# A change to a kernel

A Trainium2 kernel in raw Bass. Each change is traced through the code before it is run; then its result is given, and at the end why.

## The inputs

The reference program's inputs, by name, type and shape:

~~~text
L0_attn_a_x: float32 [8, 512, 256]
L0_attn_a_w_qkv: float32 [768, 256]
L0_attn_a_w_proj: float32 [256, 256]
L0_attn_a_b_proj: float32 [256]
L0_attn_a_rpe_q_table: float32 [16, 16, 63]
L0_attn_a_rpe_k_table: float32 [16, 16, 63]
L0_attn_a_rpe_v_table: float32 [16, 63, 16]
L0_attn_b_wq: float32 [1024, 256]
L0_attn_b_wk: float32 [1024, 256]
L0_attn_b_wv: float32 [1024, 256]
L0_attn_b_wo: float32 [256, 1024]
L0_attn_b_q_gamma: float32 [1024]
L0_attn_b_k_gamma: float32 [1024]
L0_ffn_gate_w: float32 [16, 256]
L0_ffn_Wg: float32 [16, 1024, 256]
L0_ffn_Wu: float32 [16, 1024, 256]
L0_ffn_Wd: float32 [16, 256, 1024]
L0_ffn_Sg: float32 [512, 256]
L0_ffn_Su: float32 [512, 256]
L0_ffn_Sd: float32 [256, 512]
~~~

## The kernel

This version passes the check below. Parts that the changes do not touch are left out, as marked.

~~~python
from contextlib import ExitStack, contextmanager
import numpy as np
import concourse.bass as bass
from concourse import mybir
F32 = mybir.dt.float32
F32R = mybir.dt.float32r
I32 = mybir.dt.int32
ACT = mybir.ActivationFunctionType
ALU = mybir.AluOpType
AX = mybir.AxisListType
ds = bass.ds
P = 128
B, T, C = 8, 512, 256
NT = T // P
KC = C // P
# ... lines 16 to 28 left out
BC = BH * BD
WINDOW = 128
RMS_EPS = 1e-6
B_SCALE = BD ** -0.5
E = 16
CAP = B * T * 2 // E
CT = CAP // P
I_E = 4 * C
I_S = 2 * C
class Chain:
    def __init__(self, engine, sem, start=0):
        self.engine, self.sem, self.start, self.n = engine, sem, start, 0
    def link(self, instruction):
        instruction.then_inc(self.sem, 1)
        self.n += 1
        self.engine.wait_ge(self.sem, self.start + self.n)
    def mark(self, instruction):
        instruction.then_inc(self.sem, 1)
        self.n += 1
    def settle(self):
        self.engine.wait_ge(self.sem, self.start + self.n)
def hold(engine, sem, value, held):
    engine.wait_ge(sem, value)
    engine.sem_inc(held, 1)
class Store:
# ... lines 54 to 56 left out
    def sb(self, name, shape, dt=F32):
        return self.ctx.enter_context(self.nc.sbuf_tensor(f"{self.tag}_{name}", shape, dt))
    def ps(self, name, shape):
        return self.ctx.enter_context(self.nc.psum_tensor(f"{self.tag}_{name}", shape, F32))
    def sem(self, name):
        self.sems.append(self.ctx.enter_context(self.nc.semaphore(f"{self.tag}_{name}")))
        return self.sems[-1]
    @contextmanager
    def programs(self):
        with self.nc.Block() as block:
            yield block
        with self.nc.Block() as ending:
            @ending.gpsimd
            def _(pool):
# ... lines 71 to 79 left out
def norm_stage(nc, tag, ident_d, x_d, xnT_d, attn=None, x1_d=None, xn_d=None, gate=None, scores=None):
    with ExitStack() as ctx:
# ... lines 82 to 93 left out
        x_in = [s.sem(f"x_in{p}") for p in range(2)]
        chain = s.sem("chain")
        held = s.sem("held")
# ... lines 97 to 100 left out
        xT_ready = s.sem("xT_ready")
# ... lines 102 to 134 left out
        def _(sp):
# ... lines 136 to 141 left out
            def load(n, p):
                sp.dma_start(x[:, p, :, :], by_token(x_d, n)).then_inc(x_in[p], 16)
                if attn:
                    sp.dma_start(o[:, p, :, :], by_token(o_d, n)).then_inc(x_in[p], 16)
# ... lines 146 to 186 left out
        def _(pe):
            pe.wait_ge(const_in, 16 * n_const)
            def first(i, p):
# ... lines 190 to 192 left out
                pe.wait_ge(x_in[p], 16 * n_load * i + 16 * n_load)
# ... lines 194 to 205 left out
            def transpose(i, p):
# ... lines 207 to 209 left out
                for k in range(KC):
                    for t in range(NT):
                        last = nc.tensor.transpose(ps_xT[k][:, t * P:(t + 1) * P], xn[:, p, t, k * P:(k + 1) * P], ident[:, :])
                    last.then_inc(xT_ready, 1)
# ... lines 214 to 236 left out
        def _(act):
            act.sem_inc(xnT_ready, KC)
            def first(i, p):
                n = 2 * i + p
                if attn:
                    for k in range(KC):
                        act.wait_ge(oT_ready, KC * n + k + 1)
                        nc.scalar.copy(oT[:, k, :], ps_oT[k][:, :]).then_inc(oT_copied, 1)
            def copy(i, p):
                n = 2 * i + p
                act.wait_ge(xnT_out[p], 16 * i + 16)
                for k in range(KC):
                    act.wait_ge(xT_ready, KC * n + k + 1)
                    nc.scalar.copy(xnT[:, p, k, :], ps_xT[k][:, :]).then_inc(xnT_ready, 1)
# ... lines 251 to 266 left out
        def _(pool):
# ... lines 268 to 273 left out
        def _(dve):
            FIRST = 2 * NT + (3 if attn else 0)
            SECOND = 3 if gate is not None else 0
            if attn:
                dve.sem_inc(y_taken, 1)
                dve.wait_ge(const_in, 16 * n_const)
            if gate is not None:
                dve.sem_inc(shifted, 1)
            def first(i, p, ch, start=False):
                n = 2 * i + p
                dve.wait_ge(x_in[p], 16 * n_load * i + 16 * n_load)
                if attn:
# ... lines 286 to 291 left out
                    dve.sem_inc(y_taken, 1)
# ... lines 293 to 295 left out
                dve.sem_inc(held, 1)
# ... lines 297 to 299 left out
                nc.vector.tensor_scalar(var[:, :, :], mv[:, :, 1:2], LN_EPS, None, ALU.add).then_inc(mv_ready, 1)
# ... lines 301 to 308 left out
            def second(i, p, ch):
# ... lines 310 to 314 left out
                nc.vector.tensor_tensor(sm[:, :, :], ps_l[:, :, :], mx[:, :, :].to_broadcast([P, NT, E]), ALU.subtract).then_inc(shifted, 1)
# ... lines 316 to 320 left out
            def step(i, p):
                ch = Chain(dve, chain, FIRST + (FIRST + SECOND) * (2 * i + p))
                first(i + p, 1 - p, ch)
                second(i, p, ch)
                assert ch.n == FIRST + SECOND
# ... lines 326 to 331 left out
def route_stage(nc, tag, const, scores, st, thr, slot_token, slot_weight):
    with ExitStack() as ctx:
        s = Store(nc, ctx, tag)
        ident = s.sb("ident", [P, P])
        same = s.sb("same", [P, P])
        before = s.sb("before", [P, P])
# ... lines 338 to 345 left out
        parts = s.sb("parts", [P, 2, T])
        partsT = s.sb("partsT", [P, 2, NT, P])
        count = s.sb("count", [P, 1])
# ... lines 349 to 351 left out
        part = s.sb("part", [P, 3, NT * B, E])
# ... lines 353 to 356 left out
        ps_c = s.ps("ps_c", [P, 1])
# ... lines 358 to 360 left out
        chain = s.sem("chain")
        counted = s.sem("counted")
        summed = s.sem("summed")
# ... lines 364 to 371 left out
        def _(sp):
            for tile, dram in ((ident, "ident"), (same, "same"), (before, "before"), (iota, "iota"), (token, "token")):
                sp.dma_start(tile[:, :], const[dram]).then_inc(const_in, 16)
        @block.tensor
        def _(pe):
            pe.wait_ge(const_in, 16 * 5)
            for r in range(3):
                pe.wait_ge(counted, r + 1)
                table = same if r == 0 else before
                nc.tensor.matmul(ps_c[:, :], table[:, :], count[:, :], start=True, stop=True).then_inc(summed, 1)
# ... lines 382 to 399 left out
        def _(dve):
            ch = Chain(dve, chain)
            rounds = [0]
            def total(count_of, op, scalar):
                nc.vector.tensor_scalar(work[:, :], count_of, scalar, None, op, op1=ALU.add, accum_out=count[:, :]).then_inc(counted, 1)
                rounds[0] += 1
                dve.wait_ge(summed, rounds[0])
# ... lines 407 to 413 left out
            ch.link(nc.vector.tensor_tensor_scan(pos[:, :], ones[:, :], equal[:, :], offset[:, :], ALU.mult, ALU.add))
            ch.link(nc.vector.scalar_tensor_tensor(equal[:, :], pos[:, :], need[:, :], equal[:, :], ALU.is_le, ALU.mult))
            ch.link(nc.vector.scalar_tensor_tensor(sel[:, :], st[:, :], thr[:, :], equal[:, :], ALU.is_gt, ALU.add))
            total(sel[:, :], ALU.mult, 1.0)
            ch.link(nc.vector.tensor_copy(offset[:, :], ps_c[:, :]))
            ch.link(nc.vector.tensor_tensor_scan(pos[:, :], ones[:, :], sel[:, :], offset[:, :], ALU.mult, ALU.add))
            ch.link(nc.vector.tensor_tensor(pos[:, :], pos[:, :], sel[:, :], ALU.mult))
            ch.link(nc.vector.tensor_scalar(pos[:, :], pos[:, :], -1.0, None, ALU.add))
# ... lines 422 to 424 left out
            nc.vector.tensor_copy(parts[:, :, :], posi[:, :, :]).then_inc(parts_ready, 1)
# ... lines 426 to 430 left out
            ch.link(nc.vector.tensor_tensor(hit[:, :, :], slot_tile.unsqueeze(2).to_broadcast([P, NT * P, CT]),
                                            iota[:, 0:CT].unsqueeze(1).to_broadcast([P, NT * P, CT]), ALU.is_equal))
            sc = scores[:, :, :, :].rearrange("p t b e -> p (t b e)")
            flat = lambda k: part[:, k, :, :].rearrange("p m e -> p (m e)")
            ch.mark(nc.vector.tensor_copy(part[:, 0, :, :], token[:, :].unsqueeze(2).to_broadcast([P, NT * B, E])))
            ch.link(nc.vector.tensor_single_scalar(flat(1).bitcast(I32), sc.bitcast(I32), HIGH_BITS, ALU.bitwise_and))
            ch.link(nc.vector.tensor_tensor(flat(2), sc, flat(1), ALU.subtract))
            def one_hot(e, q):
                low = partsT[:, 1, :, :].rearrange("p t (b e) -> p (t b) e", e=E)[:, :, ds(e, 1)]
                mine = hit[:, :, :].rearrange("p (m e) c -> p m e c", e=E)[:, :, ds(e, 1), :].rearrange("p m a c -> p m (a c)")
                for k in range(3):
                    nc.vector.tensor_tensor(value[:, q, :, k, :], mine, part[:, k, :, ds(e, 1)].to_broadcast([P, NT * B, CT]), ALU.mult).then_inc(value_ready, 1)
# ... lines 443 to 445 left out
            def take(e, q):
                dve.wait_ge(found_ready, e + 1)
                nc.vector.tensor_copy(found[:, ds(e, 1), :].rearrange("p a s -> p (a s)"), ps_f[q][:, :]).then_inc(taken, 1)
            dve.sem_inc(taken, 2)
            one_hot(0, 0)
            one_hot(1, 1)
            with nc.vector.Fori(0, E // 2 - 1) as i:
# ... lines 453 to 460 left out
            nc.vector.tensor_tensor(slot_weight[:, :, :], slot_weight[:, :, :], ps_s[:, :, 2, :], ALU.add)
BITS = [1 << k for k in range(30, -1, -1)] + [0]
def threshold_dve(nc, dve, ch, n, t, summed, counted):
    st, thr, bits, cand, got, work, count, ps_c = t
    dve.wait_ge(summed, (len(BITS) if n is None else n) + 1)
    ch.link(nc.vector.tensor_scalar(got[:, :], ps_c[:, :], CAP - 0.5, cand[:, :], ALU.is_ge, ALU.mult))
    ch.link(nc.vector.tensor_tensor(thr[:, :], thr[:, :], got[:, :], ALU.max))
    if n is not None:
        ch.link(nc.vector.tensor_tensor(cand[:, :].bitcast(I32), thr[:, :].bitcast(I32), bits[:, ds(n, 1)], ALU.bitwise_or))
        nc.vector.tensor_scalar(work[:, :], st[:, :], cand[:, :], None, ALU.is_ge, op1=ALU.add, accum_out=count[:, :]).then_inc(counted, 1)
def threshold_pe(nc, pe, n, same, count, ps_c, counted, summed):
    pe.wait_ge(counted, n + 1)
    nc.tensor.matmul(ps_c[:, :], same[:, :], count[:, :], start=True, stop=True).then_inc(summed, 1)
def split_piece(nc, ch, masked, x, high, rest):
    ch.link(nc.vector.tensor_single_scalar(masked.bitcast(I32), x.bitcast(I32), HIGH_BITS, ALU.bitwise_and))
# ... lines 476 to 520 stand in the diff
        ident = s.sb("ident", [P, P])
        same = s.sb("same", [P, P])
        bits = s.sb("bits", [P, len(BITS)], I32)
        cand = s.sb("cand", [P, 1])
        got = s.sb("got", [P, 1])
# ... lines 526 to 535 stand in the diff
        table_in = s.sem("table_in")
        st_ready = s.sem("st_ready")
        counted = s.sem("counted")
        summed = s.sem("summed")
        w_in = s.sem("w_in")
# ... lines 541 to 575 stand in the diff
            store(B // 2 - 1, 0, False)
            store(B // 2 - 1, 1, False)
            for p in range(2):
                sp.wait_ge(y_out[p], 16 * (B // 2))
        @block.tensor
        def _(pe):
            pe.wait_ge(table_in, 16 * 3)
# ... lines 583 to 611 stand in the diff
            dve.wait_ge(table_in, 16 * 3)
# ... lines 613 to 711 stand in the diff
                nc.gpsimd.tensor_copy(index[:, q, :], slot_token[:, ds(e, 1), :].rearrange("p a c -> p (a c)")).then_inc(index_ready, 1)
                hold(pool, index_ready, e + 1, held)
                for t in range(CT):
                    nc.gpsimd.indirect_dma_start(xg[:, q, t, :], None, rows_xn, bass.IndirectOffsetOnAxis(index[:, q, t:t + 1], 0),
                                                 bounds_check=B * T - 1).then_inc(gathered[q], 16)
            def step(i, q, more, first=False):
                e = 2 * i + q
                if not first or q:
                    hold(pool, added[1 - q], DONE * (i + q), held)
                if more:
# ... lines 722 to 728 stand in the diff
            step(0, 0, True, first=True)
            step(0, 1, True, first=True)
            with nc.gpsimd.Fori(1, E // 2 - 1) as i:
                step(i, 0, True)
                step(i, 1, True)
            step(E // 2 - 1, 0, True)
            step(E // 2 - 1, 1, False)
            for q in range(2):
                pool.wait_ge(added[q], DONE * (E // 2))
        @block.tensor
# ... lines 739 to 825 stand in the diff
        place = sum(x[0] != "scores" for x in order[:order.index(("scores", k))]) + lag
        out.insert(min(place, len(order) - len(lags)) + k, ("scores", k))
    return out
WINDOW_ORDER = [
    ("out_T", 0), ("scores", 0), ("out_T", 1), ("scores", 1), ("out", 0), ("probs_T", 0), ("probs_T", 1), ("q", 0),
    ("scores", 2), ("q", 1), ("values", 0), ("probs_T", 2), ("values", 1), ("probs_T", 3), ("k", 0),
    ("scores", 3), ("k", 1), ("values", 2), ("probs_T", 4), ("v", 0), ("values", 3), ("q_T", 0), ("probs_T", 5),
    ("q_T", 1), ("values", 4), ("probs_T", 6), ("values", 5), ("k_T", 0), ("probs_T", 7), ("values", 6), ("k_T", 1),
# ... lines 834 to 838 left out
def window_stage(nc, tag, const, x_d, xnT_d, wqT_d, wkT_d, wvT_d, woT_d, gamma_d, bias_d, y_d):
    CH = BC // P
    HALVES = 2
    HW = BC // HALVES
    with ExitStack() as ctx:
        s = Store(nc, ctx, tag)
        ident = s.sb("ident", [P, P])
        wT = {kind: [s.sb(f"w{kind}_{part}", [P, KC, BC], F32R) for part in ("high", "rest")] for kind in ("q", "k", "v")}
        woT = s.sb("woT", [P, CH, C])
# ... lines 848 to 850 left out
        xT = s.sb("xT", [P, 2, KC, P])
        xs = [s.sb(f"x_{part}", [P, 2, KC, P], F32R) for part in ("high", "rest")]
        masked = s.sb("masked", [P, HW])
        x = s.sb("x", [P, 2, C])
        raw = s.sb("raw", [P, 2, BC])
# ... lines 856 to 874 left out
        ps_s = [[s.ps(f"ps_s{q}{r}", [P, 2, 2 * P]) for r in range(2)] for q in range(2)]
        ps_p = [s.ps(f"ps_p{q}", [P, 2, 2, P]) for q in range(2)]
        ps_o = s.ps("ps_o", [P, HW])
        ps_w = s.ps("ps_w", [P, HW])
        w_in = {kind: s.sem(f"w_in_{kind}") for kind in ("q", "k", "v")}
        early_in = s.sem("early_in")
        late_in = s.sem("late_in")
        xT_in = [s.sem(f"xT_in{p}") for p in range(2)]
        x_in = [s.sem(f"x_in{p}") for p in range(2)]
        y_out = [s.sem(f"y_out{p}") for p in range(2)]
        chain = s.sem("chain")
        held = s.sem("held")
        half_set = s.sem("half_set")
        w_split = s.sem("w_split")
        x_split = s.sem("x_split")
# ... lines 890 to 907 left out
        def steps(b, t, first, last, order=WINDOW_ORDER):
# ... lines 909 to 927 left out
        def section_number(b, t, kind, k):
            early = isinstance(b, int) and b == 0 and t < 2
# ... lines 930 to 945 left out
        def _(sp):
            def load_xT(b, t):
                sp.dma_start(xT[:, t % 2, :, :], xnT_d[ds(b, 1)].rearrange("a p k t -> p (a k) t")[:, :, t * P:(t + 1) * P]).then_inc(xT_in[t % 2], 16)
# ... lines 949 to 953 left out
            def unit(b, t, first, last):
# ... lines 955 to 962 left out
                sp.dma_start(x[:, t % 2, :], tokens(x_d, b, t)).then_inc(x_in[t % 2], 16)
            load_xT(0, 0)
            for tile, dram, sem in ((w_whole["q"], wqT_d, w_in["q"]), (ident, const["ident"], early_in), (gamma, gamma_d, early_in),
                                    (w_whole["k"], wkT_d, w_in["k"]), (w_whole["v"], wvT_d, w_in["v"]), (bias, bias_d, late_in), (woT, woT_d, late_in)):
                sp.dma_start(tile[tuple(slice(None) for _ in tile.shape)], dram).then_inc(sem, 16)
# ... lines 968 to 974 left out
        def _(pe):
            pe.sem_inc(transposed, 2)
            pe.sem_inc(valued, 2)
            pe.wait_ge(early_in, 16 * 2)
            def section(kind, k, n, b, t):
# ... lines 980 to 982 left out
                if kind in ("q", "k", "v"):
                    if kind == "q" and k == 0:
                        pe.wait_ge(x_split, w + 1)
                    if k == 0:
                        pe.wait_ge(w_split, 1 + ("q", "k", "v").index(kind))
                    terms = [(c, x_part, w_part) for c in range(KC) for x_part, w_part in ((1, 0), (0, 0), (0, 1))]
# ... lines 989 to 991 left out
                elif kind in ("q_T", "k_T"):
                    which = 0 if kind == "q_T" else 1
                    pe.wait_ge(normed_ready, 2 * w + which + 3)
# ... lines 995 to 1049 left out
        def _(act):
            act.sem_inc(exped, 4)
            def section(kind, k, n, b, t):
# ... lines 1053 to 1055 left out
                if kind in ("q", "k"):
                    which = 0 if kind == "q" else 1
                    nc.scalar.activation(square[:, :], ps_w[:, :], ACT.Square, accum_out=ss[:, which, k:k + 1]).then_inc(squared, 1)
                    return
                by_chunk = ps_w[:, :].rearrange("p (c t) -> p c t", t=P)
                if kind == "v":
                    copy = nc.scalar.copy(v[:, t, k * HW:(k + 1) * HW], ps_w[:, :])
                elif kind == "q_T":
                    copy = nc.scalar.copy(qT[:, t % 2, 4 * k:4 * k + 4, :], by_chunk)
                elif kind == "k_T":
                    copy = nc.scalar.copy(kT[:, 4 * k:4 * k + 4, t * P:(t + 1) * P], by_chunk)
                else:
                    copy = nc.scalar.copy(oT[:, 4 * k:4 * k + 4, :], by_chunk)
                copy.then_inc(emptied, 1)
# ... lines 1070 to 1091 left out
        def _(pool):
            nc.gpsimd.memset(minus_half[:, :], -0.5).then_inc(half_set, 1)
            pool.sem_inc(normed_ready, 2)
            pool.wait_ge(half_set, 1)
            with nc.gpsimd.Fori(0, NT * B) as w:
# ... lines 1097 to 1099 left out
                for i in range(2):
                    nc.gpsimd.tensor_scalar(normed[:, i, :], raw[:, i, :], rrms[:, i:i + 1], 1.0, ALU.mult, ALU.mult).then_inc(normed_ready, 1)
        @block.vector
        def _(dve):
            dve.sem_inc(biased, 8)
            dve.sem_inc(copied, 2)
            dve.sem_inc(o_taken, 1)
            LINKS = 6
            def split_x(b, t, ch):
                hold(dve, xT_in[t % 2], 16 * uses(b, t), held)
                flat = lambda x: x[:, t % 2, :, :].rearrange("p k t -> p (k t)")
                split_piece(nc, ch, masked[:, 0:KC * P], flat(xT), *[flat(part) for part in xs])
                dve.sem_inc(x_split, 1)
            def section(kind, k, n, b, t, ch):
                w = NT * b + t
                if kind in ("q", "k"):
                    which = 0 if kind == "q" else 1
                    dve.wait_ge(squared, 4 * w + 2 * which + k + 1)
# ... lines 1118 to 1120 left out
                    nc.vector.tensor_tensor(raw[:, which, half], ps_w[:, :], gamma[:, which, half], ALU.mult).then_inc(emptied, 1)
                    if kind == "k" and k == 1:
                        ch.link(nc.vector.tensor_tensor(ms[:, :], ss[:, :, 0], ss[:, :, 1], ALU.add))
                        nc.vector.tensor_scalar(ms[:, :], ms[:, :], 1.0 / BC, RMS_EPS, ALU.mult, ALU.add).then_inc(ms_ready, 1)
                elif kind == "out":
                    dve.wait_ge(x_in[t % 2], 16 * uses(b, t))
                    dve.wait_ge(filled, n + 1)
                    nc.vector.tensor_tensor(x[:, t % 2, :], x[:, t % 2, :], ps_w[:, 0:C], ALU.add).then_inc(emptied, 1)
# ... lines 1129 to 1190 left out
def relative_stage(nc, tag, const, xnT_d, wT_d, rows_d, table_d, base_d, bins_d, bins_base_d, vbase_d, scratch, o_d):
    Q, K = 0, 1
    W4 = HG * WIN
    with ExitStack() as ctx:
# ... lines 1195 to 1206 left out
        xT = s.sb("xT", [P, KC, T])
        qk = s.sb("qk", [P, 2, T])
        masked = s.sb("masked", [P, T])
        high = s.sb("high", [P, 2, T], F32R)
        rest = s.sb("rest", [P, 2, T], F32R)
# ... lines 1212 to 1246 left out
        chain = s.sem("chain")
        pool_chain = s.sem("pool_chain")
        held = s.sem("held")
        folded = s.sem("folded")
        set_up = s.sem("set_up")
        xT_in = s.sem("xT_in")
# ... lines 1253 to 1264 left out
        summed = s.sem("summed")
# ... lines 1266 to 1280 left out
        def steps(b, g, first, last, order=RELATIVE_ORDER):
# ... lines 1282 to 1312 left out
        def section_number(b, g, kind, k):
            early = isinstance(b, int) and b == 0 and g < 2
# ... lines 1315 to 1321 left out
        def _(sp):
# ... lines 1323 to 1356 left out
        def _(pe):
# ... lines 1358 to 1460 left out
        def _(act):
# ... lines 1462 to 1534 left out
        def _(pool):
# ... lines 1536 to 1557 left out
        def _(dve):
            SETUP = 3
# ... lines 1560 to 1653 left out
def hybrid_block(nc, ins, out):
    def scratch(name, shape):
        return nc.dram_tensor(name, shape, F32, kind="Internal").ap()
    with ExitStack() as ctx:
# ... lines 1658 to 1668 left out
        def mixture(tag, x, y):
            with nc.sbuf_tensor(f"{tag}_st", [P, T], F32) as st, nc.sbuf_tensor(f"{tag}_thr", [P, 1], F32) as thr:
# ... lines 1671 to 1682 left out
def constants():
# ... lines 1684 to 1707 left out
    masked = (dist > 0) | (dist < -WINDOW)
    b_bias = np.where(masked[:, None], f(-1e9 / B_SCALE), slopes[None, :, None] * dist[:, None].astype(f) / f(B_SCALE))
    same = p[:, None] % E == p[None] % E
# ... lines 1711 to 1733 left out
    last = BUCKETS - 1
# ... lines 1735 to 1789 left out
~~~

## The check

Each version is built for the chip and then run in the instruction-level simulator with its race detector on. The run must end, and the outputs must be finite and agree with the reference within bounds. A version can fail by a data race, a semaphore race, a deadlock, NaN or inf, wrong values, a read of memory that it has not written, or a refusal by the build. The simulator fills memory that was never written with NaN and refuses most reads of bytes that still belong to an earlier tile.

## Change 1, to the kernel above

~~~diff
--- before.py
+++ after.py
@@ -476,45 +476,55 @@
     ch.mark(nc.vector.tensor_copy(high, masked))
     ch.mark(nc.vector.tensor_tensor(rest, x, masked, ALU.subtract))
     ch.settle()
-def hidden_pe(nc, pe, n, hidden, x, g, u, ps_g, ps_u, gu_ready, h_ready, between=lambda j: None):
-    for j in range(hidden):
-        q = j % 2
-        pe.wait_ge(h_ready, hidden * n + j + 1)
-        for ps, w in ((ps_g[q], g), (ps_u[q], u)):
-            terms = [(k, a, b) for k in range(KC) for a, b in ((1, 0), (0, 0), (0, 1))]
-            for k, a, b in terms:
-                last = nc.tensor.matmul(ps[:, :], w[a][:, k, j * P:(j + 1) * P], x[b][:, k, :],
-                                        start=((k, a, b) == terms[0]), stop=((k, a, b) == terms[-1]))
-        last.then_inc(gu_ready, 1)
-        between(j)
-def hidden_act(nc, act, n, hidden, ps_g, gelu, gu_ready, h_ready, gelu_ready):
-    for j in range(hidden):
-        act.wait_ge(gu_ready, hidden * n + j + 1)
-        act.wait_ge(h_ready, hidden * n + j + 1)
-        nc.scalar.activation(gelu[:, j % 2, :], ps_g[j % 2][:, :], ACT.Gelu).then_inc(gelu_ready, 1)
-def hidden_dve(nc, dve, n, hidden, ps_u, gelu, hT, gelu_ready, h_ready, between=lambda j: None):
-    for j in range(hidden):
-        dve.wait_ge(gelu_ready, hidden * n + j + 1)
-        nc.vector.tensor_tensor(hT[:, j, :], gelu[:, j % 2, :], ps_u[j % 2][:, :], ALU.mult).then_inc(h_ready, 1)
-        between(j)
-def down_pe(nc, pe, n, hidden, hT, dT, ps_d, h_ready, d_ready, d_taken):
-    pe.wait_ge(h_ready, hidden * n + hidden + 2)
+def rest_of(nc, rest, x, high):
+    return nc.vector.tensor_tensor(rest, x, high.bitcast(F32), ALU.subtract)
+THREE = ((1, 0), (0, 0), (0, 1))
+RING = 4
+LAG = 2
+def hidden_pe(nc, pe, s, slot, x, g, u, j, ps_g, ps_u, gu_ready, h_ready):
+    q = slot % 2
+    pe.wait_ge(h_ready, s + 1)
+    for ps, w in ((ps_g[q], g), (ps_u[q], u)):
+        terms = [(k, a, b) for k in range(KC) for a, b in THREE]
+        for k, a, b in terms:
+            last = nc.tensor.matmul(ps[:, :], w[a][:, k, j * P:(j + 1) * P], x[b][:, k, :],
+                                    start=((k, a, b) == terms[0]), stop=((k, a, b) == terms[-1]))
+    last.then_inc(gu_ready, 1)
+def down_pe(nc, pe, s, slot, h, d, j, hidden, ps_d, hs_ready, down_done):
+    pe.wait_ge(hs_ready, s + 1)
     for t in range(NT):
-        pe.wait_ge(d_taken, NT * n + t + 1)
-        for j in range(hidden):
-            last = nc.tensor.matmul(ps_d[t % 2][:, :], hT[:, j, t * P:(t + 1) * P], dT[:, j, :], start=(j == 0), stop=(j == hidden - 1))
-        last.then_inc(d_ready, 1)
+        for a, b in THREE:
+            last = nc.tensor.matmul(ps_d[t // 2][:, t % 2, :], h[b][:, slot, t * P:(t + 1) * P], d[a][:, j, :],
+                                    start=(j == 0 and t % 2 == 0 and (a, b) == THREE[0]), stop=(j == hidden - 1 and (a, b) == THREE[-1]),
+                                    skip_group_check=True)
+    last.then_inc(down_done, 1)
+def gelu_act(nc, act, s, slot, ps_g, gelu, gu_ready, h_ready, gelu_ready):
+    act.wait_ge(gu_ready, s + 1)
+    act.wait_ge(h_ready, s + 1)
+    nc.scalar.activation(gelu[:, slot % 2, :], ps_g[slot % 2][:, :], ACT.Gelu).then_inc(gelu_ready, 1)
+def high_act(nc, act, s, slot, raw, h, h_ready, down_done, hh_ready):
+    act.wait_ge(h_ready, s + 3)
+    act.wait_ge(down_done, s + 1)
+    nc.scalar.copy(h[0][:, slot, :], raw[:, slot % 2, :]).then_inc(hh_ready, 1)
+def product_dve(nc, dve, s, slot, ps_u, gelu, raw, gelu_ready, hs_ready, h_ready):
+    dve.wait_ge(gelu_ready, s + 1)
+    dve.wait_ge(hs_ready, s + 1)
+    nc.vector.tensor_tensor(raw[:, slot % 2, :], gelu[:, slot % 2, :], ps_u[slot % 2][:, :], ALU.mult).then_inc(h_ready, 1)
+def rest_dve(nc, dve, s, slot, raw, h, hh_ready, hs_ready):
+    dve.wait_ge(hh_ready, s + 1)
+    rest_of(nc, h[1][:, slot, :], raw[:, slot % 2, :], h[0][:, slot, :]).then_inc(hs_ready, 1)
 def shared_stage(nc, tag, const, scores, st, thr, xnT_d, x_d, gT_d, uT_d, dT_d, y_d):
     HB = I_S // P
-    assert HB * B == len(BITS)
+    PIECES = 2 * KC + HB * C // T
+    assert HB * B == len(BITS) and HB == RING
     with ExitStack() as ctx:
         s = Store(nc, ctx, tag)
         gT = s.sb("gT", [P, KC, I_S])
         uT = s.sb("uT", [P, KC, I_S])
         dT = s.sb("dT", [P, HB, C])
-        masked = s.sb("masked", [P, T])
         g = [s.sb(f"g_{part}", [P, KC, I_S], F32R) for part in ("high", "rest")]
         u = [s.sb(f"u_{part}", [P, KC, I_S], F32R) for part in ("high", "rest")]
+        d = [s.sb(f"d_{part}", [P, HB, C], F32R) for part in ("high", "rest")]
         xT = s.sb("xT", [P, 2, KC, T])
         xs = [s.sb(f"x_{part}", [P, 2, KC, T], F32R) for part in ("high", "rest")]
         x = s.sb("x", [P, 2, NT, C])
@@ -526,10 +536,11 @@
         work = s.sb("work", [P, T])
         count = s.sb("count", [P, 1])
         gelu = s.sb("gelu", [P, 2, T])
-        hT = s.sb("hT", [P, 2, HB, T])
+        raw = s.sb("raw", [P, 2, T])
+        h = [s.sb(f"h_{part}", [P, RING, T], F32R) for part in ("high", "rest")]
         ps_g = [s.ps(f"ps_g{q}", [P, T]) for q in range(2)]
         ps_u = [s.ps(f"ps_u{q}", [P, T]) for q in range(2)]
-        ps_d = [s.ps(f"ps_d{q}", [P, C]) for q in range(2)]
+        ps_d = [s.ps(f"ps_d{q}", [P, 2, C]) for q in range(2)]
         ps_t = s.ps("ps_t", [P, T])
         ps_c = s.ps("ps_c", [P, 1])
         search = (st, thr, bits, cand, got, work, count, ps_c)
@@ -541,35 +552,49 @@
         xT_in = [s.sem(f"xT_in{p}") for p in range(2)]
         x_in = [s.sem(f"x_in{p}") for p in range(2)]
         chain = s.sem("chain")
-        held = s.sem("held")
+        w_high = s.sem("w_high")
         w_split = s.sem("w_split")
+        x_high = s.sem("x_high")
         x_split = s.sem("x_split")
         gu_ready = s.sem("gu_ready")
         gelu_ready = s.sem("gelu_ready")
         h_ready = s.sem("h_ready")
-        d_ready = s.sem("d_ready")
+        hh_ready = s.sem("hh_ready")
+        hs_ready = s.sem("hs_ready")
+        down_done = s.sem("down_done")
         d_taken = s.sem("d_taken")
         y_out = [s.sem(f"y_out{p}") for p in range(2)]
         block = ctx.enter_context(s.programs())
+        def weight_pieces():
+            for w, parts in ((gT, g), (uT, u)):
+                for k in range(KC):
+                    yield w[:, k, :], parts[0][:, k, :], parts[1][:, k, :]
+            for j in range(0, HB, 2):
+                yield [w[:, j:j + 2, :].rearrange("p j c -> p (j c)") for w in (dT, *d)]
         @block.sync
         def _(sp):
-            def load(n, p):
+            def load_xT(n, p):
                 sp.dma_start(xT[:, p, :, :], by_channel(xnT_d, n)).then_inc(xT_in[p], 16)
+            def load_x(n, p):
                 sp.dma_start(x[:, p, :, :], by_token(x_d, n)).then_inc(x_in[p], 16)
             for tile, name in ((ident, "ident"), (same, "same"), (bits, "bits")):
                 sp.dma_start(tile[:, :], const[name]).then_inc(table_in, 16)
             sp.dma_start(gT[:, :, :], gT_d).then_inc(w_in, 16)
             sp.dma_start(uT[:, :, :], uT_d).then_inc(w_in, 16)
-            load(0, 0)
-            load(1, 1)
             sp.dma_start(dT[:, :, :], dT_d).then_inc(w_in, 16)
+            for p in range(2):
+                load_xT(p, p)
+                load_x(p, p)
             def store(i, p, more):
                 n = 2 * i + p
-                sp.wait_ge(d_taken, NT * n + NT + 2)
+                if more:
+                    sp.wait_ge(x_split, KC * n + KC)
+                    load_xT(n + 2, p)
+                sp.wait_ge(d_taken, NT * n + NT)
                 sp.dma_start(by_token(y_d, n), x[:, p, :, :]).then_inc(y_out[p], 16)
                 if more:
                     sp.wait_ge(y_out[p], 16 * i + 16)
-                    load(n + 2, p)
+                    load_x(n + 2, p)
             with nc.sync.Fori(0, B // 2 - 1) as i:
                 store(i, 0, True)
                 store(i, 1, True)
@@ -583,29 +608,60 @@
             for t in range(NT):
                 last = nc.tensor.transpose(ps_t[:, t * P:(t + 1) * P], scores[:, t, :, :].rearrange("p b e -> p (b e)"), ident[:, :])
             last.then_inc(st_ready, 1)
-            pe.wait_ge(w_in, 16 * 3)
-            pe.wait_ge(w_split, 1)
-            with nc.tensor.Fori(0, B // 2) as i:
-                for p in range(2):
-                    pe.wait_ge(x_split, 2 * i + p + 1)
-                    hidden_pe(nc, pe, 2 * i + p, HB, [x_[:, p, :, :] for x_ in xs], g, u, ps_g, ps_u, gu_ready, h_ready,
-                              lambda j: threshold_pe(nc, pe, HB * (2 * i + p) + j, same, count, ps_c, counted, summed))
-                    down_pe(nc, pe, 2 * i + p, HB, hT[:, p, :, :], dT, ps_d, h_ready, d_ready, d_taken)
+            pe.wait_ge(w_split, PIECES)
+            def down(step, j):
+                if j == 0:
+                    pe.wait_ge(d_taken, step)
+                down_pe(nc, pe, step, j, h, d, j, HB, ps_d, hs_ready, down_done)
+            def batch(i, p, first):
+                n = 2 * i + p
+                pe.wait_ge(x_split, KC * n + KC)
+                for j in range(HB):
+                    step = HB * n + j
+                    hidden_pe(nc, pe, step, j, [part[:, p, :, :] for part in xs], g, u, j, ps_g, ps_u, gu_ready, h_ready)
+                    threshold_pe(nc, pe, step, same, count, ps_c, counted, summed)
+                    if not first or j >= LAG:
+                        down(step - LAG, (j - LAG) % HB)
+            batch(0, 0, True)
+            batch(0, 1, False)
+            with nc.tensor.Fori(1, B // 2) as i:
+                batch(i, 0, False)
+                batch(i, 1, False)
+            for j in range(HB - LAG, HB):
+                down(HB * (B - 1) + j, j)
             threshold_pe(nc, pe, len(BITS), same, count, ps_c, counted, summed)
         @block.scalar
         def _(act):
-            with nc.scalar.Fori(0, B) as n:
-                hidden_act(nc, act, n, HB, ps_g, gelu, gu_ready, h_ready, gelu_ready)
+            act.sem_inc(down_done, RING)
+            def split_x(i, p):
+                act.wait_ge(xT_in[p], 16 * i + 16)
+                for k in range(KC):
+                    nc.scalar.copy(xs[0][:, p, k, :], xT[:, p, k, :]).then_inc(x_high, 1)
+            act.wait_ge(w_in, 16 * 3)
+            for w, high, _ in weight_pieces():
+                nc.scalar.copy(high, w).then_inc(w_high, 1)
+            split_x(0, 0)
+            def batch(i, p, more):
+                for j in range(HB):
+                    step = HB * (2 * i + p) + j
+                    gelu_act(nc, act, step, j, ps_g, gelu, gu_ready, h_ready, gelu_ready)
+                    if more and j == 0:
+                        split_x(i + p, 1 - p)
+                    high_act(nc, act, step, j, raw, h, h_ready, down_done, hh_ready)
+            with nc.scalar.Fori(0, B // 2 - 1) as i:
+                batch(i, 0, True)
+                batch(i, 1, True)
+            batch(B // 2 - 1, 0, True)
+            batch(B // 2 - 1, 1, False)
         @block.vector
         def _(dve):
             dve.sem_inc(h_ready, 2)
-            dve.sem_inc(d_taken, 2)
-            LINKS = 3 * KC + 3 * HB
-            def split_x(ch, i, p):
-                hold(dve, xT_in[p], 16 * i + 16, held)
+            dve.sem_inc(hs_ready, 2)
+            LINKS = 3 * HB
+            def split_x(n, p):
+                dve.wait_ge(x_high, KC * n + KC)
                 for k in range(KC):
-                    split_piece(nc, ch, masked[:, :], xT[:, p, k, :], *[part[:, p, k, :] for part in xs])
-                dve.sem_inc(x_split, 1)
+                    rest_of(nc, xs[1][:, p, k, :], xT[:, p, k, :], xs[0][:, p, k, :]).then_inc(x_split, 1)
             ch = Chain(dve, chain)
             ch.mark(nc.vector.memset(thr[:, :], 0.0))
             ch.mark(nc.vector.memset(cand[:, :], 0.0))
@@ -613,99 +669,103 @@
             dve.wait_ge(st_ready, 1)
             ch.link(nc.vector.tensor_copy(st[:, :], ps_t[:, :]))
             nc.vector.tensor_scalar(work[:, :], st[:, :], cand[:, :], None, ALU.is_ge, op1=ALU.add, accum_out=count[:, :]).then_inc(counted, 1)
-            dve.wait_ge(w_in, 16 * 3)
-            for w, parts in ((gT, g), (uT, u)):
-                for k in range(KC):
-                    split_piece(nc, ch, masked[:, :], w[:, k, :], *[part[:, k, :] for part in parts])
-            dve.sem_inc(w_split, 1)
+            for m, (w, high, rest) in enumerate(weight_pieces()):
+                dve.wait_ge(w_high, m + 1)
+                rest_of(nc, rest, w, high).then_inc(w_split, 1)
             SETUP = ch.n
-            split_x(ch, 0, 0)
-            def step(i, p, more):
+            split_x(0, 0)
+            def finish(n, p, i):
+                dve.wait_ge(x_in[p], 16 * i + 16)
+                dve.wait_ge(down_done, RING + HB * n + HB)
+                for t in range(NT):
+                    nc.vector.tensor_tensor(x[:, p, t, :], x[:, p, t, :], ps_d[t // 2][:, t % 2, :], ALU.add).then_inc(d_taken, 1)
+            def batch(i, p, first=False, more=True):
                 n = 2 * i + p
-                ch = Chain(dve, chain, LINKS * n + SETUP + 3 * KC)
-                hidden_dve(nc, dve, n, HB, ps_u, gelu, hT[:, p, :, :], gelu_ready, h_ready,
-                           lambda j: threshold_dve(nc, dve, ch, HB * n + j, search, summed, counted))
-                if more:
-                    split_x(ch, i + p, 1 - p)
-                dve.wait_ge(x_in[p], 16 * i + 16)
-                for t in range(NT):
-                    dve.wait_ge(d_ready, NT * n + t + 1)
-                    nc.vector.tensor_tensor(x[:, p, t, :], x[:, p, t, :], ps_d[t % 2][:, :], ALU.add).then_inc(d_taken, 1)
-            with nc.vector.Fori(0, B // 2 - 1) as i:
-                step(i, 0, True)
-                step(i, 1, True)
-            step(B // 2 - 1, 0, True)
-            step(B // 2 - 1, 1, False)
+                ch = Chain(dve, chain, LINKS * n + SETUP)
+                for j in range(HB):
+                    step = HB * n + j
+                    product_dve(nc, dve, step, j, ps_u, gelu, raw, gelu_ready, hs_ready, h_ready)
+                    threshold_dve(nc, dve, ch, step, search, summed, counted)
+                    rest_dve(nc, dve, step, j, raw, h, hh_ready, hs_ready)
+                    if more and j == 0:
+                        split_x(n + 1, 1 - p)
+                    if j == LAG - 1 and not first:
+                        finish(n - 1, 1 - p, i + p - 1)
+            batch(0, 0, first=True)
+            batch(0, 1)
+            with nc.vector.Fori(1, B // 2 - 1) as i:
+                batch(i, 0)
+                batch(i, 1)
+            batch(B // 2 - 1, 0)
+            batch(B // 2 - 1, 1, more=False)
+            finish(B - 1, 1, B // 2 - 1)
             threshold_dve(nc, dve, Chain(dve, chain, LINKS * B + SETUP), None, search, summed, counted)
 def expert_stage(nc, tag, ident_d, xn_d, slot_token, slot_weight, gT_d, uT_d, dT_d, y_d):
     HB = I_E // P
     DONE = 16 * CT
+    PIECES = [(m, k, i) for m in (0, 1) for k in range(KC) for i in range(0, I_E, T)] + [(2, 0, i) for i in range(0, HB * C, T)]
+    UP = 2 * KC * I_E // T
+    EACH = len(PIECES)
     rows_xn = xn_d.rearrange("b t c -> (b t) c")
     rows_y = y_d.rearrange("b t c -> (b t) c")
     with ExitStack() as ctx:
         s = Store(nc, ctx, tag)
         ident = s.sb("ident", [P, P])
-        gT = s.sb("gT", [P, 2, KC, I_E])
-        uT = s.sb("uT", [P, 2, KC, I_E])
-        dT = s.sb("dT", [P, 2, HB, C])
-        masked = s.sb("masked", [P, T])
+        whole = [s.sb("gT", [P, KC, I_E]), s.sb("uT", [P, KC, I_E]), s.sb("dT", [P, 1, HB * C])]
         g = [s.sb(f"g_{part}", [P, 2, KC, I_E], F32R) for part in ("high", "rest")]
         u = [s.sb(f"u_{part}", [P, 2, KC, I_E], F32R) for part in ("high", "rest")]
+        d = [s.sb(f"d_{part}", [P, 2, 1, HB * C], F32R) for part in ("high", "rest")]
         index = s.sb("index", [P, 2, CT], I32)
         xg = s.sb("xg", [P, 2, CT, C])
-        xT = s.sb("xT", [P, 2, KC, T])
         xs = [s.sb(f"x_{part}", [P, 2, KC, T], F32R) for part in ("high", "rest")]
         gelu = s.sb("gelu", [P, 2, T])
-        hT = s.sb("hT", [P, HB, T])
+        raw = s.sb("raw", [P, 2, T])
+        h = [s.sb(f"h_{part}", [P, RING, T], F32R) for part in ("high", "rest")]
         eo = s.sb("eo", [P, 2, CT, C])
         ps_x = [s.ps(f"ps_x{k}", [P, T]) for k in range(KC)]
         ps_g = [s.ps(f"ps_g{q}", [P, T]) for q in range(2)]
         ps_u = [s.ps(f"ps_u{q}", [P, T]) for q in range(2)]
-        ps_d = [s.ps(f"ps_d{q}", [P, C]) for q in range(2)]
+        ps_d = [s.ps(f"ps_d{q}", [P, 2, C]) for q in range(2)]
         ident_in = s.sem("ident_in")
-        up_in = [s.sem(f"up_in{q}") for q in range(2)]
-        down_in = [s.sem(f"down_in{q}") for q in range(2)]
+        w_in = [s.sem(f"{m}_in") for m in "gud"]
         held = s.sem("held")
-        chain = s.sem("chain")
+        w_high = s.sem("w_high")
         w_split = s.sem("w_split")
+        x_high = s.sem("x_high")
         x_split = s.sem("x_split")
         index_ready = s.sem("index_ready")
         gathered = [s.sem(f"gathered{q}") for q in range(2)]
         x_T = s.sem("x_T")
-        xT_ready = s.sem("xT_ready")
         gu_ready = s.sem("gu_ready")
         gelu_ready = s.sem("gelu_ready")
         h_ready = s.sem("h_ready")
-        d_ready = s.sem("d_ready")
+        hh_ready = s.sem("hh_ready")
+        hs_ready = s.sem("hs_ready")
+        down_done = s.sem("down_done")
         d_taken = s.sem("d_taken")
         added = [s.sem(f"added{q}") for q in range(2)]
         block = ctx.enter_context(s.programs())
+        X_STEP = 5
+        def piece(q, m):
+            which, k, i = PIECES[m]
+            parts = (g, u, d)[which]
+            return whole[which][:, k, i:i + T], parts[0][:, q, k, i:i + T], parts[1][:, q, k, i:i + T]
+        def pieces_at(j):
+            return range(2 * j, min(2 * j + 2, EACH))
         @block.sync
         def _(sp):
             sp.dma_start(ident[:, :], ident_d).then_inc(ident_in, 16)
-            def load_up(e, q):
-                sp.dma_start(gT[:, q, :, :], gT_d[ds(e, 1)].rearrange("a p k i -> p (a k) i")).then_inc(up_in[q], 16)
-                sp.dma_start(uT[:, q, :, :], uT_d[ds(e, 1)].rearrange("a p k i -> p (a k) i")).then_inc(up_in[q], 16)
-            def load_down(e, q):
-                sp.dma_start(dT[:, q, :, :], dT_d[ds(e, 1)].rearrange("a p k i -> p (a k) i")).then_inc(down_in[q], 16)
-            def step(i, q, up=True):
-                e = 2 * i + q
-                if up:
-                    sp.wait_ge(w_split, e + 2)
-                    load_up(e + 3, 1 - q)
-                sp.wait_ge(d_ready, CT * e + CT)
-                load_down(e + 2, q)
-            load_up(0, 0)
-            load_up(1, 1)
-            load_down(0, 0)
-            load_down(1, 1)
-            sp.wait_ge(w_split, 1)
-            load_up(2, 0)
-            with nc.sync.Fori(0, E // 2 - 2) as i:
-                step(i, 0)
-                step(i, 1)
-            step(E // 2 - 2, 0)
-            step(E // 2 - 2, 1, up=False)
+            def load(e, m):
+                dram = (gT_d, uT_d, dT_d)[m]
+                sp.dma_start(whole[m][:, :, :].rearrange("p k i -> p (k i)"), dram[ds(e, 1)].rearrange("a p k i -> p (a k i)")).then_inc(w_in[m], 16)
+            def next_loads(e):
+                for m, last in enumerate((UP // 2, UP, EACH)):
+                    sp.wait_ge(w_split, EACH * e + last)
+                    load(e + 1, m)
+            for m in range(3):
+                load(0, m)
+            with nc.sync.Fori(0, E - 1) as e:
+                next_loads(e)
         @block.gpsimd
         def _(pool):
             def gather(e, q):
@@ -722,7 +782,7 @@
                     hold(pool, x_T, KC * e + KC, held)
                     gather(e + 1, 1 - q)
                 for t in range(CT):
-                    hold(pool, d_taken, CT * e + t + 3, held)
+                    hold(pool, d_taken, CT * e + t + 1, held)
                     nc.gpsimd.indirect_dma_start(rows_y, bass.IndirectOffsetOnAxis(index[:, q, t:t + 1], 0), eo[:, q, t, :], None,
                                                  bounds_check=B * T - 1, compute_op=ALU.add).then_inc(added[q], 16)
             gather(0, 0)
@@ -739,87 +799,127 @@
         def _(pe):
             def transpose_rows(i, q, e):
                 pe.wait_ge(gathered[q], DONE * i + DONE)
+                pe.wait_ge(x_split, KC * e + KC)
                 for k in range(KC):
                     for t in range(CT):
                         last = nc.tensor.transpose(ps_x[k][:, t * P:(t + 1) * P], xg[:, q, t, k * P:(k + 1) * P], ident[:, :])
                     last.then_inc(x_T, 1)
-            def step(i, q, more):
+            def down(e, q, j, step):
+                if j == 0:
+                    pe.wait_ge(w_split, EACH * e + EACH)
+                    pe.wait_ge(d_taken, CT * e)
+                by_block = [part[:, q, :, :].rearrange("p a (j c) -> p (a j) c", c=C) for part in d]
+                down_pe(nc, pe, step, j % RING, h, by_block, j, HB, ps_d, hs_ready, down_done)
+            def expert(i, q, first=False, more=True):
                 e = 2 * i + q
-                pe.wait_ge(w_split, e + 1)
-                pe.wait_ge(x_split, e + 1)
-                hidden_pe(nc, pe, e, HB, *[[part[:, q, :, :] for part in parts] for parts in (xs, g, u)], ps_g, ps_u, gu_ready, h_ready)
-                if more:
-                    transpose_rows(i + q, 1 - q, e + 1)
-                pe.wait_ge(down_in[q], 16 * i + 16)
-                down_pe(nc, pe, e, HB, hT, dT[:, q, :, :], ps_d, h_ready, d_ready, d_taken)
+                pe.wait_ge(w_split, EACH * e + UP)
+                pe.wait_ge(x_split, KC * e + 2 * KC)
+                for j in range(HB):
+                    step = HB * e + j
+                    hidden_pe(nc, pe, step, j, *[[part[:, q, :, :] for part in parts] for parts in (xs, g, u)], j, ps_g, ps_u, gu_ready, h_ready)
+                    if j >= LAG:
+                        down(e, q, j - LAG, step - LAG)
+                    elif not first:
+                        down(e - 1, 1 - q, HB + j - LAG, step - LAG)
+                    if more and j == X_STEP:
+                        transpose_rows(i + q, 1 - q, e + 1)
             pe.sem_inc(x_T, KC)
+            pe.sem_inc(x_split, KC)
             pe.wait_ge(ident_in, 16)
             transpose_rows(0, 0, 0)
-            with nc.tensor.Fori(0, E // 2 - 1) as i:
-                step(i, 0, True)
-                step(i, 1, True)
-            step(E // 2 - 1, 0, True)
-            step(E // 2 - 1, 1, False)
+            expert(0, 0, first=True)
+            expert(0, 1)
+            with nc.tensor.Fori(1, E // 2 - 1) as i:
+                expert(i, 0)
+                expert(i, 1)
+            expert(E // 2 - 1, 0)
+            expert(E // 2 - 1, 1, more=False)
+            for j in range(HB - LAG, HB):
+                down(E - 1, 1, j, HB * (E - 1) + j)
         @block.scalar
         def _(act):
-            def copy_rows(e, q):
+            act.sem_inc(down_done, RING)
+            def split_w(e, q, m):
+                which = PIECES[m][0]
+                if m in (0, UP // 2, UP):
+                    act.wait_ge(w_in[which], 16 * e + 16)
+                w, high, _ = piece(q, m)
+                nc.scalar.copy(high, w).then_inc(w_high, 1)
+            def split_x(e, q):
                 for k in range(KC):
                     act.wait_ge(x_T, KC * e + k + 1 + KC)
-                    nc.scalar.copy(xT[:, q, k, :], ps_x[k][:, :]).then_inc(xT_ready, 1)
-            def step(i, q, more):
-                hidden_act(nc, act, 2 * i + q, HB, ps_g, gelu, gu_ready, h_ready, gelu_ready)
-                if more:
-                    copy_rows(2 * i + q + 1, 1 - q)
-            copy_rows(0, 0)
+                    nc.scalar.copy(xs[0][:, q, k, :], ps_x[k][:, :]).then_inc(x_high, 1)
+            def expert(i, q, more=True):
+                e = 2 * i + q
+                for j in range(HB):
+                    step = HB * e + j
+                    gelu_act(nc, act, step, j, ps_g, gelu, gu_ready, h_ready, gelu_ready)
+                    mine = pieces_at(j) if more else ()
+                    for m in mine[:1]:
+                        if m == UP:
+                            act.wait_ge(down_done, RING + HB * e)
+                        split_w(e + 1, 1 - q, m)
+                    high_act(nc, act, step, j % RING, raw, h, h_ready, down_done, hh_ready)
+                    for m in mine[1:]:
+                        split_w(e + 1, 1 - q, m)
+                    if more and j == X_STEP + 1:
+                        split_x(e + 1, 1 - q)
+            for m in range(EACH):
+                split_w(0, 0, m)
+            split_x(0, 0)
             with nc.scalar.Fori(0, E // 2 - 1) as i:
-                step(i, 0, True)
-                step(i, 1, True)
-            step(E // 2 - 1, 0, True)
-            step(E // 2 - 1, 1, False)
+                expert(i, 0)
+                expert(i, 1)
+            expert(E // 2 - 1, 0)
+            expert(E // 2 - 1, 1, more=False)
         @block.vector
         def _(dve):
             dve.sem_inc(h_ready, 2)
-            dve.sem_inc(d_taken, 2)
-            PIECES = [(w, parts, k, slice(i, i + T)) for w, parts in ((gT, g), (uT, u)) for k in range(KC) for i in range(0, I_E, T)]
-            LINKS = 3 * (len(PIECES) + KC)
-            def split_w(ch, i, q, j):
-                if j >= len(PIECES):
-                    return
-                if j == 0:
-                    hold(dve, up_in[q], 32 * i + 32, held)
-                w, parts, k, columns = PIECES[j]
-                split_piece(nc, ch, masked[:, :], w[:, q, k, columns], *[part[:, q, k, columns] for part in parts])
-                if j == len(PIECES) - 1:
-                    dve.sem_inc(w_split, 1)
-            def split_x(ch, e, q):
-                hold(dve, xT_ready, KC * e + KC, held)
+            dve.sem_inc(hs_ready, 2)
+            def split_w(e, q, m):
+                w, high, rest = piece(q, m)
+                dve.wait_ge(w_high, EACH * e + m + 1)
+                rest_of(nc, rest, w, high).then_inc(w_split, 1)
+            def split_x(e, q):
                 for k in range(KC):
-                    split_piece(nc, ch, masked[:, :], xT[:, q, k, :], *[part[:, q, k, :] for part in xs])
-                dve.sem_inc(x_split, 1)
-            def step(i, q, first=False, more=True):
-                e = 2 * i + q
-                ch = Chain(dve, chain, LINKS * e + LINKS)
-                hidden_dve(nc, dve, e, HB, ps_u, gelu, hT, gelu_ready, h_ready, (lambda j: split_w(ch, i + q, 1 - q, j)) if more else (lambda j: None))
-                if more:
-                    split_x(ch, e + 1, 1 - q)
-                if not first:
+                    dve.wait_ge(x_high, KC * e + k + 1)
+                    rest_of(nc, xs[1][:, q, k, :], ps_x[k][:, :], xs[0][:, q, k, :]).then_inc(x_split, 1)
+            def finish(e, q, i, early):
+                if not early:
                     dve.wait_ge(added[q], DONE * i)
+                dve.wait_ge(down_done, RING + HB * e + HB)
                 for t in range(CT):
-                    dve.wait_ge(d_ready, CT * e + t + 1)
-                    nc.vector.tensor_tensor(eo[:, q, t, :], ps_d[t % 2][:, :],
+                    nc.vector.tensor_tensor(eo[:, q, t, :], ps_d[t // 2][:, t % 2, :],
                                             slot_weight[:, ds(e, 1), t:t + 1].rearrange("p a c -> p (a c)").to_broadcast([P, C]),
                                             ALU.mult).then_inc(d_taken, 1)
-            ch = Chain(dve, chain)
-            for j in range(len(PIECES)):
-                split_w(ch, 0, 0, j)
-            split_x(ch, 0, 0)
-            step(0, 0, first=True)
-            step(0, 1, first=True)
-            with nc.vector.Fori(1, E // 2 - 1) as i:
-                step(i, 0)
-                step(i, 1)
-            step(E // 2 - 1, 0)
-            step(E // 2 - 1, 1, more=False)
+            def expert(i, q, first=False, more=True, early=False):
+                e = 2 * i + q
+                for j in range(HB):
+                    step = HB * e + j
+                    mine = pieces_at(j) if more else ()
+                    product_dve(nc, dve, step, j, ps_u, gelu, raw, gelu_ready, hs_ready, h_ready)
+                    for m in mine[:1]:
+                        split_w(e + 1, 1 - q, m)
+                    rest_dve(nc, dve, step, j % RING, raw, h, hh_ready, hs_ready)
+                    for m in mine[1:]:
+                        split_w(e + 1, 1 - q, m)
+                    if more and j == X_STEP + 1:
+                        split_x(e + 1, 1 - q)
+                    if j == LAG - 1 and not first:
+                        finish(e - 1, 1 - q, i + q - 1, early)
+            for m in range(EACH):
+                split_w(0, 0, m)
+            split_x(0, 0)
+            expert(0, 0, first=True)
+            expert(0, 1, early=True)
+            expert(1, 0, early=True)
+            expert(1, 1)
+            with nc.vector.Fori(2, E // 2 - 1) as i:
+                expert(i, 0)
+                expert(i, 1)
+            expert(E // 2 - 1, 0)
+            expert(E // 2 - 1, 1, more=False)
+            finish(E - 1, 1, E // 2 - 1, False)
 def scores_later(order, lags):
     out = [x for x in order if x[0] != "scores"]
     for k, lag in enumerate(lags):
~~~

### Trace

1. The hunks in order.
 - Helpers: `hidden_pe` becomes one step. `down_pe` does too; `rest_of`, `gelu_act`, `high_act`, `product_dve` and `rest_dve` are new, with RING = 4, LAG = 2 and semaphores hh_ready, hs_ready and down_done beside h_ready.
 - Shared buffers: `masked` and `hT` go; `d`, `raw` [P,2,T], `h` [P,4,T] and `ps_d` [P,2,C] come in.
 - Shared SP: xT and x are loaded separately, gated by x_split and d_taken.
 - Shared PE, ACT and DVE: ACT now writes the high parts, DVE the rest parts, and `finish` drains ps_d.
 - Expert stage: the same pipeline, single-buffered `whole` weights, w_in per kind, x split from ps_x, 12 pieces per expert.

2. Space. PSUM in shared: g 2, u 2, d 2 (2×256×4 = 2 KiB each), t 1, c 1, so 8 banks. Expert: x 2, g 2, u 2, d 2, so 8. Expert SBUF: whole 24 KiB, g/u/d parts 96 KiB, xg 8, xs 16, gelu 4, raw 4, h 16, eo 8, about 176.5 KiB against 208 usable. Growth over the old stage is about 2.5 KiB. This fits.

3. ps_d accumulation. Start is set only for j == 0, t even, first term. The second half's first matmul has no start. The Trainium skill's PSUM page states that a first matmul clears the bits of the whole 2 KiB bank on the written quadrants, and that a later matmul overwrites where the bit is clear. t = 0 clears bank 0, then t = 1 overwrites columns 256 to 511 and later ones add. Correct.

4. Operands. `rest_of` subtracts SBUF from SBUF, or ps_x from SBUF: one PSUM input at most. `scalar.copy` into F32R reads SBUF or PSUM. `weight_pieces` yields 2·2 + 2 = 6 and PIECES = 4 + 4·256/512 = 6. Legal by the rules at hand; how the F32R write rounds is not described by the Trainium skill.

5. h_ready. DVE adds 2 first, so after product s the value is s + 3. `hidden_pe` waits `h_ready, s + 1`: products through s−2 are done, freeing ps_g/ps_u of that parity. `gelu_act` uses the same value for gelu's two slots. `high_act` waits `h_ready, s + 3`: product s itself. All three match their needs.

6. down_done. ACT adds RING = 4; `high_act` waits `down_done, s + 1`, so downs through s−4 are done and ring slot s%4 is free. `finish` waits RING + HB·n + HB, so all HB downs of that batch are done. For n = 0 in shared: 8 = 4 + 4. Correct.

7. hs_ready. `dve.sem_inc(hs_ready, 2)` comes first, and each `rest_dve` adds 1, so rest s finishing makes it s + 3. `product_dve` waits `hs_ready, s + 1`, meaning rests through s−2 are done: right for the two slots of raw. `down_pe` waits `pe.wait_ge(hs_ready, s + 1)` as well, yet it reads `h[b][:, slot, ...]` of step s itself. For s = 0 it needs 3 and asks for 1, already met by the initial 2. For s = 5 it needs 8 and asks for 6, met by rests 0 to 3. Question: does something else order rest s before down s?

8. Shared test. Down(s) runs at step s + 2, after `threshold_pe(step)` with `counted >= step + 1`. That increment comes from `threshold_dve(step-1)`, issued on DVE after rest(step−2) = rest(s). This orders it only if a later DVE completion covers an earlier one. DVE is a FIFO queue, so it may. The last two downs after the loop, s = 30 and 31, follow `threshold_pe(31)`, which needs only `threshold_dve(30)`. That is issued after rest(29) but before rest(30). No printed wait therefore covers rest(30) or rest(31): hs_ready is asked for 31 and 32, met by rests through 28 and 29.

9. Expert test. There is no threshold there. At step 2 PE does `hidden_pe(2)`, waiting h_ready ≥ 3, so product 0 is done, then down(0) waiting hs_ready ≥ 1, plus w_split ≥ 12 and d_taken ≥ 0. After product 0 DVE still runs `rest_dve(0)`, which waits hh_ready ≥ 1 from ACT's copy into h[0]. PE's path holds no wait on hh_ready, and its hs_ready wait is satisfied by the seed. w_split ≥ 12 refers to expert 0's preloaded pieces, all before product 0. So ACT's write of h[0][:,0,:] and DVE's write of h[1][:,0,:] are unordered with PE's reads. At a middle trip, step 42, s = 40, the wait is 41, meaning rest 38; product 40 is covered, rest 40 is not. At the end, s = 127 waits 128, meaning rest 125. The race holds at essentially every step.

10. Would the values still come out? Between product s and down s PE runs at least part of a hidden step, 12 matmuls of 512 columns, while high and rest are two short passes. Timing may give finished data in many cases. At the tail of each stage, down(B's last) follows its product with little in between, so stale or first-lap data could be consumed. Either way the accesses are unordered, and a race detector does not rely on timing.

11. Remaining places, briefly. xT reload waits x_split KC·n + KC, and rest follows x_high, so ACT and DVE readers are done. ps_d reuse: d_taken ≥ HB·n = NT·n in shared and CT·e in expert, with 4 per batch. `whole` reload waits w_split 12e + 4, 8, 12, matching g, u, d pieces. d's slot reuse waits down_done RING + HB·e before piece 8. ps_x reuse waits x_split with PE's seed KC, and expert reads wait KC·e + 2·KC. The scatter waits d_taken CT·e + t + 1 without a seed, right since the seed of 2 is gone. No cycle: finish(n−1) at j = 1 needs down(4n−1), which PE issues at step 4n + 1 after product 4n−1.

12. Weighing. The build and the remaining counters close. The wait in `down_pe` omits the seed of 2, so PE's reads of h are ordered with neither ACT's nor DVE's writes of the same step, plainly so in the expert stage and at the shared tail. A read of a first-lap slot before it is written is possible but depends on timing. The forecast is a data race on h.

Verdict before the run: it fails with a data race (chance of passing: 4 in 100).

### Result

The version failed with a data race.

~~~text
RaceCondition: Single-core race (core 0)
READ(fs_h_high) without proper synchronization with prior op WRITE(fs_h_high) which is Activation instruction #1996, but this READ is only synchronized with Activation instructions through #1995.
Prior Instruction I-11988 : ACT TensorCopy wait:S[fs_down_done]>=31 out=[dt.float32r@fs_h_high_set+1024:[[2048, 128], [1, 512]]] in=[dt.float32@fs_raw_set:[[1024, 128], [1, 512]]]  update:S[fs_hh_ready]++1
Current Instruction I-11801 :  PE Matmult wait:S[fs_hs_ready]>=31 out=[dt.float32@fs_ps_d0_set:[[512, 128], [1, 256]]] in=[dt.float32r@fs_d_rest_set+512:[[1024, 128], [1, 256]], dt.float32r@fs_h_high_set+1024:[[2048, 128], [1, 128]]] start_tensor_calc=False stop_tensor_calc=False tile_size=(128, 128) tile_position=(0, 0) 
Prior Instruction Traceback:
  File
~~~

## Trying a fix

Steps 7 and 8 found it. PE's read, `S[fs_hs_ready]>=31` at element 1024 of `fs_h_high`, is s = 30, slot 2. ACT's write #1996 waits `S[fs_down_done]>=31`, the same s. With DVE's seed of 2, `down_pe` must wait for s + 3, here 33.

~~~diff
--- before.py
+++ after.py
@@ -492,5 +492,5 @@
     last.then_inc(gu_ready, 1)
 def down_pe(nc, pe, s, slot, h, d, j, hidden, ps_d, hs_ready, down_done):
-    pe.wait_ge(hs_ready, s + 1)
+    pe.wait_ge(hs_ready, s + 3)
     for t in range(NT):
         for a, b in THREE:
~~~

Rest s follows ACT's high copy through hh_ready, so s + 3 orders both writes before down s in either stage. Rest s itself needs downs only through s-4, and `finish` comes after rests already issued, so no cycle appears; the last wait, 33 or 130, is reached exactly. The other printed counts recount well. What remains is a value bound, since the ACT copy into F32R replaces the bit mask, or a fault the race hid. Chance of passing: 87 in 100.

The patched version passed the check.

The run confirms that this wait closed the race and that no other fault the check can see lay behind it; the patched version was not run on a chip. It cures the fault and gives up no needed overlap. `down_pe` uses its `s` only in that wait, so its callers could pass `step + 2` instead. The forecast's last wait, "33 or 130", is wrong for the shared stage: s = 31 waits for 34.

## Why change 1 failed

The deciding rule, from the code: a wait for this step's own data must add the seed, while `product_dve`'s `s + 1`, which frees an old slot of `raw`, rightly does not. Before the change `down_pe` waited `hidden * n + hidden + 2`, seed included. The Trainium skill's architecture page calls unsynchronised access a real hazard; on a chip PE could read step 26's data in that slot (not run).

The trace in hindsight. The trace's forecast was right. Step 8 named the down that the message reports, but set it against rest 30; the message sets it against ACT's high copy, which step 12 includes.

Step 9 is false: "rest 40 is not" covered. Step 40 is j = 0 of expert 5; `pe.wait_ge(d_taken, CT * e)` needs 20, so `finish` of expert 4, issued after rest 41. "essentially every step" is also false: for experts 1 to 14, j = 0 and 1 are ordered by `d_taken` and j = 6 by `x_split`, leaving 2, 3, 4, 5 and 7. That expert race was never reported by a run of its own.

Step 2 is false: "about 2.5 KiB"; the old total is 174.5 KiB, so growth is 2 KiB.

Step 4 reverses an operand: `rest_of` subtracts the SBUF high part from `ps_x`; its count of one PSUM input holds.

Step 10's timing was a guess; the result shows only the unordered pair. Its clause that the last down "follows its product" is false: in the failing version no wait puts down 31 of the shared stage or down 127 of the expert stage after its product. Nor could those two downs consume "first-lap data": their waits still cover rests 27 and 123, the previous writes of those slots, so what they could find is stale data of steps 27 and 123. The patched `down_pe` serves both stages, so the patched version has neither race.

To carry over. When a change splits a pipeline over semaphores that start with a seed, check each wait against the seed according to whether it frees an old slot or needs this step's data, and trace the tail steps, where unrelated waits stop covering it.
